# A change to a kernel

A Trainium2 kernel in raw Bass. Each change is traced through the code before it is run; then its result is given, and at the end why.

## The inputs

From the reference program:

~~~python
kernel_name = 'mk_macaron_d1_jaxref_r8_6e96cd'
~~~

The reference program's inputs, by name, type and shape:

~~~text
L0_attn_x: float32 [4, 1024, 256]
L0_attn_WQ: float32 [2048, 256]
L0_attn_bQ: float32 [2048]
L0_attn_WK: float32 [512, 256]
L0_attn_bK: float32 [512]
L0_attn_WV: float32 [512, 256]
L0_attn_bV: float32 [512]
L0_attn_proj: float32 [2048, 256]
L0_ffn_w_gate_router: float32 [8, 256]
L0_ffn_w_gate_proj: float32 [8, 96, 256]
L0_ffn_w_up_proj: float32 [8, 96, 256]
L0_ffn_w_down_proj: float32 [8, 256, 96]
~~~

## The kernel

This version passes the check below. Parts that the changes do not touch are left out, as marked.

~~~python
from contextlib import ExitStack
import numpy as np
import concourse.bass as bass
from concourse import mybir
F32 = mybir.dt.float32
F32R = mybir.dt.float32r
BF16 = mybir.dt.bfloat16
U32 = mybir.dt.uint32
ALU = mybir.AluOpType
ACT = mybir.ActivationFunctionType
AX = mybir.AxisListType
P = 128
B, T, D = 4, 1024, 256
KD = D // P
TILES = B * T // P
# ... lines 16 to 18 left out
CT = 4
CN = CT * P
CHUNKS = TILES // CT
HS, NH, NG = 128, 16, 4
R = NH // NG
QT = T // P
EPS = 1e-5
MASKED = -3.0e38
def need(eng, sem, value):
    if isinstance(value, int) and value <= 0:
        return
    eng.wait_ge(sem, value)
class Chain:
    def __init__(self, nc, eng, sem, base, spare):
        self.nc, self.eng, self.sem, self.base, self.spare, self.n = nc, eng, sem, base, spare, 0
    def link(self, ins):
        self.n += 1
        ins.then_inc(self.sem, 1)
    def settle(self):
        self.eng.wait_ge(self.sem, self.base + self.n)
    def settle_first(self):
        self.settle()
        self.nc.vector.memset(self.spare, 0.0)
def split_terms(hi_a, lo_a, hi_b, lo_b):
    return [(hi_a, hi_b), (hi_a, lo_b), (lo_a, hi_b)]
def as_f32(ap):
    return ap.bitcast(F32)
def prep_buffers(sb):
    return {
        "stats": sb("stats", [P, CT, 6]), "mv": sb("mv", [P, CT, 2]), "veps": sb("veps", [P, CT]),
        "rstd": sb("rstd", [P, CT]), "xn": sb("xn", [P, CT, D]),
        "xt_hi": sb("xt_hi", [P, 2, KD, CN], F32R), "xt_lo": sb("xt_lo", [P, 2, KD, CN], F32R),
        "lg_t": sb("lg_t", [2 * E, CN]), "lg": sb("lg", [P, CT, E]),
        "top": sb("top", [P, CT, 8]), "top_i": sb("top_i", [P, CT, 8], U32), "top_f": sb("top_f", [P, CT, 2]),
        "gap": sb("gap", [P, CT]), "th": sb("th", [P, CT]), "spare": sb("spare", [P, 1]),
        "prob": sb("prob", [P, CT, 2]), "one1": sb("one1", [P, CT, E]), "one2": sb("one2", [P, CT, E]),
        "wtok": sb("wtok", [P, CT, E]), "wsp": sb("wsp", [P, CT, 2, E], F32R),
# ... lines 56 to 62 stand in the diff
        self.stats_done, self.rstd_done, self.xn_done = sem("stats_done"), sem("rstd_done"), sem("xn_done")
        self.xt_made, self.xt_hi_done, self.xt_lo_done = sem("xt_made"), sem("xt_hi_done"), sem("xt_lo_done")
# ... lines 65 to 71 stand in the diff
        nc.gpsimd.tensor_tensor(buf["veps"][:, :], buf["mv"][:, :, 1], self.consts["eps"][:, :],
                                ALU.add).then_inc(self.pstep, 1)
        pool.wait_ge(self.pstep, c + 1)
        nc.gpsimd.tensor_tensor(buf["rstd"][:, :], buf["veps"][:, :], self.consts["mhalf"][:, :],
                                ALU.pow).then_inc(self.rstd_done, 1)
    def xt_high(self, act, c, par, k, bank):
        act.wait_ge(self.xt_made, KD * c + k + 1)
        self.nc.scalar.activation(self.buf["xt_hi"][:, par, k, :], bank, ACT.Copy).then_inc(self.xt_hi_done, 1)
    def logits_out(self, act, c, bank):
        act.wait_ge(self.lg_made, c + 1)
        self.nc.scalar.activation(self.buf["lg_t"][:, :], bank[0:2 * E, :], ACT.Copy).then_inc(self.lg_t_done, 1)
    def tanh(self, act, c):
        act.wait_ge(self.gap_done, c + 1)
        self.nc.scalar.activation(self.buf["th"][:, :], self.buf["gap"][:, :], ACT.Tanh, scale=0.5).then_inc(self.th_done, 1)
    def weights_out(self, act, c, par, bank):
        act.wait_ge(self.wt_made, c + 1)
        self.nc.scalar.activation(self.buf["wt"][:, par, :], bank[0:2 * E, :], ACT.Copy).then_inc(self.wt_done, 1)
    def statistics(self, dve, c):
# ... lines 90 to 96 stand in the diff
        for k in range(CT):
            last = nc.vector.bn_aggr(buf["mv"][:, k, :], buf["stats"][:, k, :])
        last.then_inc(self.stats_done, 1)
    def normalise(self, dve, c):
        buf = self.buf
        dve.wait_ge(self.rstd_done, c + 1)
        need(dve, self.xt_made, KD * c)
        for k in range(CT):
            last = self.nc.vector.tensor_scalar(buf["xn"][:, k, :], self.x[:, c * CT + k, :], buf["mv"][:, k, 0:1],
                                                buf["rstd"][:, k:k + 1], ALU.subtract, ALU.mult)
        last.then_inc(self.xn_done, 1)
    def xt_low(self, dve, c, par, k, bank):
        dve.wait_ge(self.xt_hi_done, KD * c + k + 1)
        self.nc.vector.tensor_tensor(self.buf["xt_lo"][:, par, k, :], bank, as_f32(self.buf["xt_hi"][:, par, k, :]),
                                     ALU.subtract).then_inc(self.xt_lo_done, 1)
# ... lines 112 to 118 stand in the diff
        for k in range(CT):
            chain.link(nc.vector.max(top[:, k, :], lg[:, k, :]))
        chain.settle()
        nc.vector.tensor_tensor(buf["gap"][:, :], top[:, :, 0], top[:, :, 1], ALU.subtract).then_inc(self.gap_done, 1)
        for k in range(CT):
            last = nc.vector.max_index(top_i[:, k, :], top[:, k, :], lg[:, k, :])
        chain.link(last)
        chain.settle()
        chain.link(nc.vector.tensor_copy(buf["top_f"][:, :, :], top_i[:, :, 0:2]))
        chain.settle()
        i8 = self.consts["iota"][:, :].rearrange("p (k e) -> p k e", e=E)
        for r in range(2):
# ... lines 131 to 141 stand in the diff
        chain.settle()
        nc.vector.tensor_tensor(one1[:, :, :], one1[:, :, :], prob[:, :, 0:1].broadcast_to([P, CT, E]), ALU.mult)
        chain.link(nc.vector.tensor_tensor(one2[:, :, :], one2[:, :, :],
                                           prob[:, :, 1:2].broadcast_to([P, CT, E]), ALU.mult))
        chain.settle()
        chain.link(nc.vector.tensor_tensor(wtok[:, :, :], one1[:, :, :], one2[:, :, :], ALU.add))
# ... lines 148 to 154 stand in the diff
        pe.wait_ge(self.xn_done, c + 1)
        if k > 0:
            pe.wait_ge(self.xt_lo_done, KD * c + k)
        for t in range(CT):
            last = self.nc.tensor.transpose(bank[:, t * P:(t + 1) * P], self.buf["xn"][:, t, k * P:(k + 1) * P],
                                            self.consts["ident"][:, :])
        last.then_inc(self.xt_made, 1)
    def logits(self, pe, c, par, bank):
        pe.wait_ge(self.xt_lo_done, KD * (c + 1))
        terms = [(k, self.buf[xt]) for xt in ("xt_hi", "xt_lo") for k in range(KD)]
        for i, (k, xt) in enumerate(terms):
            last = self.nc.tensor.matmul(bank[0:2 * E, :], self.w["rt"][:, k, :], xt[:, par, k, :],
                                         start=i == 0, stop=i == len(terms) - 1)
        last.then_inc(self.lg_made, 1)
    def logits_by_token(self, pe, c, bank):
        pe.wait_ge(self.lg_t_done, c + 1)
        for t in range(CT):
            last = self.nc.tensor.matmul(bank[:, t * E:(t + 1) * E], self.buf["lg_t"][:, t * P:(t + 1) * P],
                                         self.consts["pair"][:, :], start=True, stop=True)
        last.then_inc(self.lg_tok_made, 1)
    def weights_by_feature(self, pe, c, bank):
        pe.wait_ge(self.wsp_done, c + 1)
        for t in range(CT):
            last = self.nc.tensor.transpose(bank[0:2 * E, t * P:(t + 1) * P],
                                            as_f32(self.buf["wsp"][:, t, :, :]).rearrange("p a e -> p (a e)"),
                                            self.consts["ident"][:, :])
        last.then_inc(self.wt_made, 1)
def moe_phase(nc, name, x, consts, w, banks, prep, load=None, store=None, fold=None, after=None):
    put_off = fold is None
    ident, sel, pair, iota = consts["ident"], consts["sel"], consts["pair"], consts["iota"]
    with ExitStack() as ctx:
        def sb(n, shape, dt=F32):
            return ctx.enter_context(nc.sbuf_tensor(f"{name}_{n}", shape, dt))
        def sem(n):
            return ctx.enter_context(nc.semaphore(f"{name}_{n}"))
# ... lines 190 to 198 left out
        gate_made, up_made, wb_made = sem("gate_made"), sem("up_made"), sem("wb_made")
        silu_done, gu_done, hid_done = sem("silu_done"), sem("gu_done"), sem("hid_done")
        hi_done, lo_done = sem("hi_done"), sem("lo_done")
        dn_made, dn_free = sem("dn_made"), sem("dn_free")
        block = ctx.enter_context(nc.Block())
        if load is not None:
# ... lines 205 to 209 left out
            gu_in, dn_in, small_in = sem("gu_in"), sem("dn_in"), sem("small_in")
            id_in, wsplit = sem("id_in"), sem("wsplit")
            att_in, folded, rep_in = sem("att_in"), sem("folded"), [sem("wq_rep_in"), sem("proj_rep_in")]
            repeats = [raw_gu[:, :, :].rearrange("p k n -> p (k n)")[:, r * NG * D:(r + 1) * NG * D] for r in range(R - 1)]
            GU_READY, RT_READY, DN_READY = 2, 5, 7
        if load is not None or store is not None:
            @block.sync
            def _(sp):
                if load is not None:
                    sp.dma_start(ident[:, :], load["ident"]).then_inc(id_in, 16)
                    for c in range(CHUNKS):
                        sp.dma_start(x[:, c * CT:(c + 1) * CT, :], load["x"][:, c * CT:(c + 1) * CT, :]).then_inc(x_in, 16)
                        sp.wait_ge(x_in, 16 * (c + 1))
                    for n in ("ident_b", "mask_b"):
                        sp.dma_start(consts[n][:, :], load[n]).then_inc(att_in, 16)
# ... lines 225 to 232 left out
                if store is not None:
                    stores = [(c * CT, CT) for c in range(CHUNKS - 1)] + [(t, 1) for t in range(TILES - CT, TILES)]
                    for t, n in stores:
                        sp.wait_ge(dn_free, t + n + 2)
                        sp.dma_start(store["out"][:, t:t + n, :], x[:, t:t + n, :]).then_inc(store["sem"], 16)
                    sp.wait_ge(store["sem"], 16 * len(stores))
        @block.gpsimd
        def _(pool):
# ... lines 241 to 247 stand in the diff
                for i, total in enumerate((load["attn"]["wq"][0], load["attn"]["proj"][0])):
                    flat = total.rearrange("p g d -> p (g d)")
                    pool.wait_ge(rep_in[i], 16 * (R - 1))
                    for r in range(R - 1):
                        nc.gpsimd.tensor_tensor(flat, flat, repeats[r], ALU.add).then_inc(folded, 1)
                        pool.wait_ge(folded, i * (R - 1) + r + 1)
                bq = load["attn"]["bq"][0]
                for r in range(1, R):
                    nc.gpsimd.tensor_tensor(bq[:, 0, :], bq[:, 0, :], bq[:, r, :], ALU.add).then_inc(folded, 1)
                    pool.wait_ge(folded, 2 * (R - 1) + r)
                after.rstd_of(pool, 0)
        @block.scalar
        def _(act):
            if load is not None:
# ... lines 262 to 268 left out
                act.dma_start(consts["eps"][:, :], load["eps"]).then_inc(small_in, 16)
                act.dma_start(consts["mhalf"][:, :], load["mhalf"]).then_inc(small_in, 16)
# ... lines 271 to 311 left out
            chunk(CHUNKS - 1, 1, True)
# ... lines 313 to 315 left out
        def _(dve):
            if load is not None:
                def split(src, dst_hi, dst_lo, count):
                    nc.vector.tensor_copy(dst_hi, src).then_inc(wsplit, 1)
                    dve.wait_ge(wsplit, count + 1)
                    nc.vector.tensor_tensor(dst_lo, src, as_f32(dst_hi), ALU.subtract).then_inc(wsplit, 1)
            def gate_up(c, fb):
# ... lines 323 to 325 left out
                nc.vector.tensor_tensor(gu[:, fb % 2, :], sg[:, fb % 2, :], up_ps[fb % 2], ALU.mult).then_inc(gu_done, 1)
            def weigh(c, fb):
# ... lines 328 to 330 left out
                nc.vector.tensor_tensor(hid[:, fb % 2, :], gu[:, fb % 2, :], wb_ps, ALU.mult).then_inc(hid_done, 1)
            def low(c, par, fb):
                n = c * FB + fb
                dve.wait_ge(hi_done, n + 1)
                nc.vector.tensor_tensor(h_lo[:, par, fb, :], hid[:, fb % 2, :], as_f32(h_hi[:, par, fb, :]),
                                        ALU.subtract).then_inc(lo_done, 1)
            def residual(c, k):
                dve.wait_ge(dn_made, CT * c + k + 1)
# ... lines 339 to 351 stand in the diff
                weigh(c, 1)
                low(c, par, 1)
                for k in range(CT):
                    if not first and not (put_off and last and k >= CT - KD):
                        residual(c - 1, k)
                    if not last and k < KD:
                        prep.xt_low(dve, c + 1, 1 - par, k, misc_ps)
# ... lines 359 to 363 left out
                if not last:
                    prep.top_two(dve, c + 1, misc_ps)
# ... lines 366 to 368 left out
                if not last:
                    prep.token_weights(dve, c + 1)
# ... lines 371 to 373 left out
            nc.vector.memset(prep.buf["spare"][:, :], 0.0).then_inc(dn_free, 2)
            if load is not None:
                prep.statistics(dve, 0)
                prep.normalise(dve, 0)
                dve.wait_ge(gu_in, 16 * 2 * KD)
                split(raw_gu[:, :, :], w["gu_hi"][:, :, :], w["gu_lo"][:, :, :], 0)
                dve.wait_ge(small_in, 16 * 6)
                split(raw_rt[:, :, :], w["rt"][:, :, 0:E], w["rt"][:, :, E:2 * E], 2)
# ... lines 382 to 387 stand in the diff
                split(raw_dn[:, :, :], w["dn_hi"][:, :, :], w["dn_lo"][:, :, :], 5)
            chunk(0, 0, True, False)
            with dve.Fori(0, (CHUNKS - 2) // 2) as j:
                chunk(2 * j + 1, 1, False, False)
                chunk(2 * j + 2, 0, False, False)
            chunk(CHUNKS - 1, 1, False, True)
            low(CHUNKS - 1, 1, FB - 1)
            if fold is not None:
                after.statistics(dve, 0)
                fold.dve(dve)
                after.normalise(dve, 0)
            else:
                for k in range(CT - KD, CT):
                    residual(CHUNKS - 2, k)
            for k in range(CT):
                residual(CHUNKS - 1, k)
        @block.tensor
        def _(pe):
# ... lines 406 to 411 left out
            def gate(c, par, fb):
                need(pe, silu_done, c * FB + fb - 1)
# ... lines 414 to 478 left out
class Fold:
    VW = D + 2
    def __init__(self, nc, aw, banks, sb, sem):
        self.nc, self.aw, self.banks = nc, aw, banks
        VW = self.VW
# ... lines 484 to 486 left out
        self.y_bias, self.v_bias = sb("y_bias", [P, KD]), sb("v_bias", [P, D + 1])
        self.made, self.high, self.pad = sem("fold_made"), sem("fold_high"), sem("fold_pad")
    def pe(self, pe, used):
        def group(out, pairs):
            for n, (a, b) in enumerate(pairs):
                last = self.nc.tensor.matmul(out, a, b, start=n == 0, stop=n == len(pairs) - 1)
            return last
# ... lines 494 to 509 left out
        group(s1[:, D:D + 1], [(bq[:, 0, g:g + 1].broadcast_to([P, P]), bk[:, g:g + 1]) for g in gs]).then_inc(self.made, 1)
    def act(self, act):
# ... lines 512 to 517 left out
        copy(self.b_f[:, :, 0:D], s0[:, :, 0:D], ACT.Copy, scale=HS ** -0.5).then_inc(self.high, 1)
        copy(self.b_f[:, :, D:D + 1], s0[:, :, D:D + 1], ACT.Copy).then_inc(self.high, 1)
# ... lines 520 to 522 left out
    def dve(self, dve):
# ... lines 524 to 526 left out
        vector.memset(self.b_f[:, :, D + 1:], 0.0).then_inc(self.pad, 1)
        dve.wait_ge(self.high, 1)
        vector.tensor_tensor(self.a_lo[:, :, :], q3, as_f32(self.a_hi[:, :, :]), ALU.subtract)
        dve.wait_ge(self.made, 3)
        vector.tensor_copy(self.y_bias[:, :], s1[:, D + 1:D + 1 + KD])
        vector.tensor_scalar(self.v_bias[:, 0:D], s1[:, 0:D], HS ** -0.5, None, ALU.mult)
        vector.tensor_copy(self.v_bias[:, D:D + 1], s1[:, D:D + 1])
        dve.wait_ge(self.high, 4)
        vector.tensor_tensor(self.b_lo[:, :, :], self.b_f[:, :, :], as_f32(self.b_hi[:, :, :]), ALU.subtract)
def attention_phase(nc, x, consts, fold, banks, first, prep):
    ident = consts["ident"]
    STEPS = B * QT
    AHEAD = CT
    VW = fold.VW
    RING = (QT + AHEAD) // CT
    VR = QT + 2
    a_hi, a_lo, b_hi, b_lo, y_bias, v_bias = fold.a_hi, fold.a_lo, fold.b_hi, fold.b_lo, fold.y_bias, fold.v_bias
    groups = [(i + CT) // CT for i in range(QT)]
    GROUPS = sum(groups)
    def group0(g):
        return g // QT * GROUPS + sum(groups[:g % QT])
    def place(t):
        return t // CT % RING, slice(t % CT * P, (t % CT + 1) * P)
    with ExitStack() as ctx:
        def sb(n, shape, dt=F32):
            return ctx.enter_context(nc.sbuf_tensor(f"att_{n}", shape, dt))
# ... lines 553 to 578 stand in the diff
        v_made, shift_done, v_f_done, v_hi_done, v_done = (sem(n) for n in ("v_made", "shift_done", "v_f_done", "v_hi_done", "v_done"))
        s_made, max_done, bias_done, exp_done = sem("s_made"), sem("max_done"), sem("bias_done"), sem("exp_done")
        pt_made, pt_hi_done, pt_lo_done = sem("pt_made"), sem("pt_hi_done"), sem("pt_lo_done")
        inv_done, pv_made, x_done = sem("inv_done"), sem("pv_made"), sem("x_done")
# ... lines 583 to 597 stand in the diff
                four, cols = place(t)
                act.wait_ge(t_made, t - CT + 1)
                nc.scalar.activation(xt_hi[:, four, :, cols], t_ps(t).rearrange("p (k c) -> p k c", k=KD),
                                     ACT.Copy).then_inc(xt_hi_done, 1)
# ... lines 602 to 608 stand in the diff
                act.wait_ge(v_f_done, t + 1)
                nc.scalar.activation(v_hi[:, t % VR, :], v_f[:, t % 2, :], ACT.Copy).then_inc(v_hi_done, 1)
            def exps(g):
                n = (g % QT + 1) * P
                act.wait_ge(bias_done, g + 1)
                need(act, inv_done, g - 1)
                nc.scalar.activation(prob[:, g % 2, 0:n], s_ps[g % 2][:, 0:n], ACT.Exp, bias=bias[:, g % 2:g % 2 + 1],
                                     accum_out=total[:, g % 2:g % 2 + 1]).then_inc(exp_done, 1)
            def pt_high(g, r):
                k = min(CT, g % QT + 1 - r * CT)
                G = group0(g) + r
                act.wait_ge(pt_made, G + 1)
                nc.scalar.activation(pt_hi[:, r * CT:r * CT + k, :].rearrange("p k c -> p (k c)"),
                                     pt_ps[G % 2][:, 0:k * P], ACT.Copy).then_inc(pt_hi_done, 1)
            first.xt_high(act, 0, 0, 0, pt_ps[0][:, :])
            first.xt_high(act, 0, 0, 1, pt_ps[1][:, :])
            y_high(0)
# ... lines 626 to 663 stand in the diff
                nc.vector.tensor_tensor(xt_lo[:, four, :, cols], t_ps(t).rearrange("p (k c) -> p k c", k=KD),
                                        as_f32(xt_hi[:, four, :, cols]), ALU.subtract).then_inc(xt_lo_done, 1)
# ... lines 666 to 684 stand in the diff
                nc.vector.tensor_reduce(neg_max[:, g % 2:g % 2 + 1], s_ps[g % 2][:, 0:(i + 1) * P], AX.X, ALU.max,
                                        negate=True).then_inc(max_done, 1)
# ... lines 687 to 693 stand in the diff
                k = min(CT, g % QT + 1 - r * CT)
                G = group0(g) + r
                dve.wait_ge(pt_hi_done, G + 1)
                blocks = slice(r * CT, r * CT + k)
                nc.vector.tensor_tensor(pt_lo[:, blocks, :].rearrange("p k c -> p (k c)"), pt_ps[G % 2][:, 0:k * P],
                                        as_f32(pt_hi[:, blocks, :]).rearrange("p k c -> p (k c)"),
                                        ALU.subtract).then_inc(pt_lo_done, 1)
            def inverse(g):
                dve.wait_ge(exp_done, g + 1)
                nc.vector.reciprocal(inv[:, g % 2:g % 2 + 1], total[:, g % 2:g % 2 + 1]).then_inc(inv_done, 1)
            def residual(g):
                dve.wait_ge(pv_made, g + 1)
                dve.wait_ge(inv_done, g + 1)
                nc.vector.scalar_tensor_tensor(x[:, g, :], pv_ps, inv[:, g % 2:g % 2 + 1], x[:, g, :],
                                               ALU.mult, ALU.add).then_inc(x_done, 1)
# ... lines 709 to 754 stand in the diff
                for n, (a, b) in enumerate(pairs):
# ... lines 756 to 793 stand in the diff
                    width = min(CN, max(n - c0, 2 * P))
                    four, _ = place(g - i + c0 // P)
                    pairs = [(a[:, g // 2 % 2, k, here], t[:, four, k, 0:width])
                             for a, t in split_terms(yt_hi, yt_lo, xt_hi, xt_lo) for k in range(KD)]
                    for m, (q, keys) in enumerate(pairs):
                        nc.tensor.matmul(s_ps[g % 2][:, c0:c0 + width], q, keys, start=m == 0, stop=False,
                                         skip_group_check=True)
                last = nc.tensor.matmul(s_ps[g % 2][:, n - P:n], consts["ident_b"][:, :], consts["mask_b"][:, :],
                                        start=False, stop=True, skip_group_check=True)
                last.then_inc(s_made, 1)
            def prob_transposes(g):
                i = g % QT
                pe.wait_ge(exp_done, g + 1)
                for r in range(groups[i]):
                    G = group0(g) + r
                    need(pe, pt_lo_done, G - 1)
# ... lines 810 to 813 left out
            def values(g):
                i = g % QT
                need(pe, x_done, g)
                pe.wait_ge(v_done, g + 1)
                pe.wait_ge(pt_lo_done, group0(g) + groups[i])
                start = g - i
                pairs = [(p[:, k, :], w[:, (start + k) % VR, :])
                         for k in range(i + 1) for p, w in split_terms(pt_hi, pt_lo, v_hi, v_lo)]
                group(pv_ps, pairs).then_inc(pv_made, 1)
            for k in range(KD):
                for t in range(CT):
                    last = nc.tensor.transpose(pt_ps[k][:, t * P:(t + 1) * P], first.buf["xn"][:, t, k * P:(k + 1) * P],
                                               ident[:, :])
                last.then_inc(first.xt_made, 1)
            pe.wait_ge(first.xt_lo_done, KD)
# ... lines 829 to 856 stand in the diff
            return ctx.enter_context(nc.sbuf_tensor(n, shape, dt))
        x = sb("x", [P, TILES, D])
        consts = {
# ... lines 860 to 863 left out
            "mhalf": sb("mhalf", [P, CT]),
            "eps": sb("eps", [P, CT]),
            "ident_b": sb("ident_b", [P, P], BF16), "mask_b": sb("mask_b", [P, P], BF16),
        }
        w = {
            "gu_hi": sb("gu_hi", [P, KD, 2 * F], F32R), "gu_lo": sb("gu_lo", [P, KD, 2 * F], F32R),
            "dn_hi": sb("dn_hi", [P, FB, D], F32R), "dn_lo": sb("dn_lo", [P, FB, D], F32R),
            "rt": sb("rt", [P, KD, 2 * E], F32R),
        }
        aw = {
            "wq": sb("wq", [P, NG, D]), "wk": sb("wk", [P, NG, D]), "wv": sb("wv", [P, NG, D]),
            "proj": sb("proj", [P, NG, D]),
# ... lines 876 to 895 left out
        banks = {
# ... lines 897 to 899 left out
        def sem(n):
            return ctx.enter_context(nc.semaphore(n))
        buf = prep_buffers(sb)
        fold = Fold(nc, aw, banks, sb, sem)
        moe1_prep, first, moe2_prep = (Prep(nc, x, consts, w, buf, lambda s, n=n: sem(f"{n}_{s}"), x_in)
                                       for n, x_in in (("prep1", sem("x_in")), ("first", None), ("prep2", None)))
# ... lines 906 to 908 left out
        moe_phase(nc, "moe2", x, consts, w, banks, moe2_prep, store={"out": out_t, "sem": sem("stored")})
# ... lines 910 to 944 left out
~~~

## The check

Each version is built for the chip and then run in the instruction-level simulator with its race detector on. The run must end, and the outputs must be finite and agree with the reference within bounds. A version can fail by a data race, a semaphore race, a deadlock, NaN or inf, wrong values, a read of memory that it has not written, or a refusal by the build. The simulator fills memory that was never written with NaN and refuses most reads of bytes that still belong to an earlier tile.

## Change 1, to the kernel above

~~~diff
--- before.py
+++ after.py
@@ -56,7 +56,8 @@
         "wt": sb("wt", [2 * E, 2, CN], F32R),
     }
 class Prep:
-    VSTEPS = 16
+    VSTEPS = 12
+    TOP_VSTEPS = 8
     def __init__(self, nc, x, consts, w, buf, sem, x_in=None):
         self.nc, self.x, self.consts, self.w, self.x_in = nc, x, consts, w, x_in
         self.buf = buf
@@ -65,7 +66,7 @@
         self.lg_made, self.lg_t_done, self.lg_tok_made = sem("lg_made"), sem("lg_t_done"), sem("lg_tok_made")
         self.gap_done, self.th_done, self.wsp_done = sem("gap_done"), sem("th_done"), sem("wsp_done")
         self.wt_made, self.wt_done = sem("wt_made"), sem("wt_done")
-        self.vstep, self.pstep = sem("vstep"), sem("pstep")
+        self.statstep, self.vstep, self.pstep = sem("statstep"), sem("vstep"), sem("pstep")
     def rstd_of(self, pool, c):
         nc, buf = self.nc, self.buf
         pool.wait_ge(self.stats_done, c + 1)
@@ -90,7 +91,7 @@
         nc, buf = self.nc, self.buf
         if self.x_in is not None:
             dve.wait_ge(self.x_in, 16 * (c + 1))
-        chain = Chain(nc, dve, self.vstep, self.VSTEPS * c, buf["spare"][:, :])
+        chain = Chain(nc, dve, self.statstep, CT * c, buf["spare"][:, :])
         for k in range(CT):
             chain.link(nc.vector.bn_stats(buf["stats"][:, k, :], self.x[:, c * CT + k, :]))
         chain.settle_first()
@@ -112,7 +113,7 @@
     def top_two(self, dve, c, bank):
         nc, buf = self.nc, self.buf
         lg, top, top_i = buf["lg"], buf["top"], buf["top_i"]
-        chain = Chain(nc, dve, self.vstep, self.VSTEPS * c + CT, buf["spare"][:, :])
+        chain = Chain(nc, dve, self.vstep, self.VSTEPS * c, buf["spare"][:, :])
         dve.wait_ge(self.lg_tok_made, c + 1)
         chain.link(nc.vector.tensor_copy(lg[:, :, :], bank[:, 0:CT * E].rearrange("p (k e) -> p k e", e=E)))
         chain.settle_first()
@@ -131,11 +132,11 @@
             last = nc.vector.tensor_tensor(buf[f"one{r + 1}"][:, :, :], i8,
                                            buf["top_f"][:, :, r:r + 1].broadcast_to([P, CT, E]), ALU.is_equal)
         chain.link(last)
-        assert CT + chain.n == 12
+        assert chain.n == self.TOP_VSTEPS
     def token_weights(self, dve, c):
         nc, buf = self.nc, self.buf
         prob, one1, one2, wtok, wsp = (buf[n] for n in ("prob", "one1", "one2", "wtok", "wsp"))
-        chain = Chain(nc, dve, self.vstep, self.VSTEPS * c + 12, buf["spare"][:, :])
+        chain = Chain(nc, dve, self.vstep, self.VSTEPS * c + self.TOP_VSTEPS, buf["spare"][:, :])
         dve.wait_ge(self.th_done, c + 1)
         nc.vector.tensor_scalar(prob[:, :, 0], buf["th"][:, :], 0.25, 0.25, ALU.mult, ALU.add)
         chain.link(nc.vector.tensor_scalar(prob[:, :, 1], buf["th"][:, :], -0.25, 0.25, ALU.mult, ALU.add))
@@ -148,7 +149,7 @@
         chain.settle()
         chain.link(nc.vector.tensor_copy(wsp[:, :, 0, :], wtok[:, :, :]))
         chain.settle()
-        assert 12 + chain.n == self.VSTEPS
+        assert self.TOP_VSTEPS + chain.n == self.VSTEPS
         nc.vector.tensor_tensor(wsp[:, :, 1, :], wtok[:, :, :], as_f32(wsp[:, :, 0, :]),
                                 ALU.subtract).then_inc(self.wsp_done, 1)
     def transposes(self, pe, c, k, bank):
@@ -241,7 +242,8 @@
             if load is not None:
                 pool.wait_ge(small_in, 16 * 6)
                 prep.rstd_of(pool, 0)
-            with pool.Fori(1, CHUNKS) as c:
+                prep.rstd_of(pool, 1)
+            with pool.Fori(2, CHUNKS) as c:
                 prep.rstd_of(pool, c)
             if load is not None:
                 pool.wait_ge(att_in, 16 * 9)
@@ -339,13 +341,13 @@
                 nc.vector.tensor_tensor(x[:, c * CT + k, :], dn_ps[k % 2][:, 0:D], x[:, c * CT + k, :],
                                         ALU.add).then_inc(dn_free, 1)
             def chunk(c, par, first, last):
-                if not last:
+                if not last and not first:
                     prep.statistics(dve, c + 1)
                 gate_up(c, 0)
                 if not first:
                     low(c - 1, 1 - par, FB - 1)
                 weigh(c, 0)
-                if not last:
+                if not last and not first:
                     prep.normalise(dve, c + 1)
                 gate_up(c, 1)
                 low(c, par, 0)
@@ -382,6 +384,8 @@
                 nc.vector.tensor_copy(sel[:, :, :], raw_sel[:, :, :]).then_inc(wsplit, 1)
                 prep.xt_low(dve, 0, 0, 0, misc_ps)
                 prep.xt_low(dve, 0, 0, 1, banks["q"][0][:, :])
+                prep.statistics(dve, 1)
+                prep.normalise(dve, 1)
                 prep.top_two(dve, 0, misc_ps)
                 prep.token_weights(dve, 0)
                 dve.wait_ge(dn_in, 16)
@@ -553,26 +557,29 @@
         def sem(n):
             return ctx.enter_context(nc.semaphore(f"att_{n}"))
         stats, mv = sb("stats", [P, 2, 6]), sb("mv", [P, 2, 2])
-        veps, rstd = sb("veps", [P, 2]), sb("rstd", [P, 2])
+        veps, rstd = sb("veps", [P, 1]), sb("rstd", [P, 1])
         xn = sb("xn", [P, 2, D])
         xt_hi, xt_lo = sb("xt_hi", [P, RING, KD, CN], F32R), sb("xt_lo", [P, RING, KD, CN], F32R)
         yt_hi, yt_lo = sb("yt_hi", [P, 2, KD, 2 * P], F32R), sb("yt_lo", [P, 2, KD, 2 * P], F32R)
         v_f = sb("v_f", [P, 2, D])
         v_hi, v_lo = sb("v_hi", [P, VR, D], F32R), sb("v_lo", [P, VR, D], F32R)
-        shift = sb("shift", [P, 2])
+        shift = sb("shift", [P, STEPS])
         neg_max, bias = sb("neg_max", [P, 2]), sb("bias", [P, 2])
         prob = sb("prob", [P, 2, T])
         total, inv = sb("total", [P, 2]), sb("inv", [P, 2])
         pt_hi, pt_lo = sb("pt_hi", [P, QT, P], F32R), sb("pt_lo", [P, QT, P], F32R)
         first.buf = {**first.buf, "xt_hi": xt_hi, "xt_lo": xt_lo}
         s_ps, pt_ps = banks["s"], banks["q"][0:2]
-        pv_ps, vy_ps = banks["q"][2][:, 0:D], banks["q"][3]
-        def shares_bank(t):
-            return (t - AHEAD) % QT >= CT
+        pv_ps = banks["q"][2][:, 0:D]
+        v_ps = banks["q"][3]
+        def before_ps(g):
+            return s_ps[(g + 1) % 2][:, CN:]
         def t_ps(t):
-            return vy_ps[:, 0:D] if shares_bank(t) else s_ps[(t - AHEAD) % 2][:, CN:CN + D]
-        prep_bank = vy_ps[:, :]
-        stats_made, stats_done, rstd_done, xn_done = (sem(n) for n in ("stats_made", "stats_done", "rstd_done", "xn_done"))
+            return (v_ps if (t - AHEAD) % 2 else before_ps(t - AHEAD))[:, 0:D]
+        def y_ps(p, m):
+            return before_ps(2 * p - 1)[:, m * 2 * P:(m + 1) * 2 * P]
+        prep_bank = v_ps[:, :]
+        stats_made, stats_done, xn_done = sem("stats_made"), sem("stats_done"), sem("xn_done")
         pstep = sem("pstep")
         t_made, xt_hi_done, xt_lo_done = sem("t_made"), sem("xt_hi_done"), sem("xt_lo_done")
         y_made, y_hi_done, y_lo_done = sem("y_made"), sem("y_hi_done"), sem("y_lo_done")
@@ -583,15 +590,29 @@
         block = ctx.enter_context(nc.Block())
         @block.gpsimd
         def _(pool):
-            for n in range(STEPS - CT):
+            def normalise(t):
+                n = t - CT
                 pool.wait_ge(stats_done, n + 1)
-                need(pool, xn_done, n - 1)
-                nc.gpsimd.tensor_tensor(veps[:, n % 2:n % 2 + 1], mv[:, n % 2, 1:2], consts["eps"][:, 0:1],
-                                        ALU.add).then_inc(pstep, 1)
-                pool.wait_ge(pstep, n + 1)
-                nc.gpsimd.tensor_tensor(rstd[:, n % 2:n % 2 + 1], veps[:, n % 2:n % 2 + 1], consts["mhalf"][:, 0:1],
-                                        ALU.pow).then_inc(rstd_done, 1)
-            prep.rstd_of(pool, 0)
+                nc.gpsimd.tensor_tensor(veps[:, :], mv[:, n % 2, 1:2], consts["eps"][:, 0:1], ALU.add).then_inc(pstep, 1)
+                pool.wait_ge(pstep, 2 * n + 1)
+                nc.gpsimd.tensor_tensor(rstd[:, :], veps[:, :], consts["mhalf"][:, 0:1], ALU.pow).then_inc(pstep, 1)
+                pool.wait_ge(pstep, 2 * n + 2)
+                need(pool, t_made, n - 1)
+                nc.gpsimd.tensor_scalar(xn[:, n % 2, :], x[:, t, :], mv[:, n % 2, 0:1], rstd[:, :],
+                                        ALU.subtract, ALU.mult).then_inc(xn_done, 1)
+            def v_low(t):
+                pool.wait_ge(v_hi_done, t + 1)
+                nc.gpsimd.tensor_tensor(v_lo[:, t % VR, :], v_f[:, t % 2, :], as_f32(v_hi[:, t % VR, :]),
+                                        ALU.subtract).then_inc(v_done, 1)
+            normalise(CT)
+            v_low(0)
+            for g in range(STEPS - 1):
+                v_low(g + 1)
+                if g + AHEAD + 1 < STEPS:
+                    normalise(g + AHEAD + 1)
+                if g == STEPS - CT:
+                    prep.rstd_of(pool, 0)
+            prep.rstd_of(pool, 1)
         @block.scalar
         def _(act):
             def xt_high(t):
@@ -602,7 +623,7 @@
             def y_high(p):
                 act.wait_ge(y_made, p + 1)
                 for m in range(KD):
-                    last = nc.scalar.activation(yt_hi[:, p % 2, m, :], vy_ps[:, m * 2 * P:(m + 1) * 2 * P], ACT.Identity,
+                    last = nc.scalar.activation(yt_hi[:, p % 2, m, :], y_ps(p, m), ACT.Identity,
                                                 bias=y_bias[:, m:m + 1])
                 last.then_inc(y_hi_done, 1)
             def v_high(t):
@@ -626,38 +647,33 @@
             v_high(0)
             for g in range(STEPS + 1):
                 if g > 0:
-                    pt_high(g - 1, 0)
+                    for r in range(groups[(g - 1) % QT]):
+                        pt_high(g - 1, r)
                 if g + 1 < STEPS:
                     v_high(g + 1)
-                if g > 0 and groups[(g - 1) % QT] > 1:
-                    pt_high(g - 1, 1)
+                if g == STEPS - 2:
+                    prep.xt_high(act, 0, 0, 0, prep_bank)
+                if g == STEPS - 1:
+                    prep.logits_out(act, 0, prep_bank)
+                    prep.tanh(act, 0)
+                if g % 2 and g + 1 < STEPS:
+                    y_high((g + 1) // 2)
                 if g + AHEAD < STEPS:
                     xt_high(g + AHEAD)
-                if g == STEPS - 1:
-                    prep.logits_out(act, 0, prep_bank)
-                if g % 2 and g + 1 < STEPS:
-                    y_high((g + 1) // 2)
                 if g < STEPS:
                     exps(g)
                 if g == STEPS - 2:
-                    prep.xt_high(act, 0, 0, 0, prep_bank)
                     prep.xt_high(act, 0, 0, 1, prep_bank)
-            prep.tanh(act, 0)
-            prep.weights_out(act, 0, 0, prep_bank)
+                if g == STEPS - 1:
+                    prep.weights_out(act, 0, 0, prep_bank)
         @block.vector
         def _(dve):
             def statistics(t):
                 n = t - CT
-                need(dve, rstd_done, n - 1)
+                need(dve, xn_done, n - 1)
                 nc.vector.bn_stats(stats[:, n % 2, :], x[:, t, :]).then_inc(stats_made, 1)
                 dve.wait_ge(stats_made, n + 1)
                 nc.vector.bn_aggr(mv[:, n % 2, :], stats[:, n % 2, :]).then_inc(stats_done, 1)
-            def normalise(t):
-                n = t - CT
-                dve.wait_ge(rstd_done, n + 1)
-                need(dve, t_made, n - 1)
-                nc.vector.tensor_scalar(xn[:, n % 2, :], x[:, t, :], mv[:, n % 2, 0:1], rstd[:, n % 2:n % 2 + 1],
-                                        ALU.subtract, ALU.mult).then_inc(xn_done, 1)
             def xt_low(t):
                 four, cols = place(t)
                 dve.wait_ge(xt_hi_done, t - CT + 1)
@@ -666,19 +682,16 @@
             def y_low(p):
                 dve.wait_ge(y_hi_done, p + 1)
                 for m in range(KD):
-                    last = nc.vector.scalar_tensor_tensor(yt_lo[:, p % 2, m, :], vy_ps[:, m * 2 * P:(m + 1) * 2 * P],
+                    last = nc.vector.scalar_tensor_tensor(yt_lo[:, p % 2, m, :], y_ps(p, m),
                                                           y_bias[:, m:m + 1], as_f32(yt_hi[:, p % 2, m, :]),
                                                           ALU.add, ALU.subtract)
                 last.then_inc(y_lo_done, 1)
             def v_value(t):
                 dve.wait_ge(v_made, t + 1)
-                nc.vector.tensor_tensor(shift[:, t % 2:t % 2 + 1], vy_ps[:, D:D + 1], v_bias[:, D:D + 1],
+                need(dve, v_done, t - 1)
+                nc.vector.tensor_tensor(shift[:, t:t + 1], v_ps[:, D:D + 1], v_bias[:, D:D + 1],
                                         ALU.add).then_inc(shift_done, 1)
-                nc.vector.tensor_tensor(v_f[:, t % 2, :], vy_ps[:, 0:D], v_bias[:, 0:D], ALU.add).then_inc(v_f_done, 1)
-            def v_low(t):
-                dve.wait_ge(v_hi_done, t + 1)
-                nc.vector.tensor_tensor(v_lo[:, t % VR, :], v_f[:, t % 2, :], as_f32(v_hi[:, t % VR, :]),
-                                        ALU.subtract).then_inc(v_done, 1)
+                nc.vector.tensor_tensor(v_f[:, t % 2, :], v_ps[:, 0:D], v_bias[:, 0:D], ALU.add).then_inc(v_f_done, 1)
             def maximum(g):
                 i = g % QT
                 dve.wait_ge(s_made, g + 1)
@@ -687,7 +700,7 @@
             def exp_bias(g):
                 dve.wait_ge(max_done, g + 1)
                 dve.wait_ge(shift_done, g + 1)
-                c = shift[:, g % 2:g % 2 + 1]
+                c = shift[:, g:g + 1]
                 nc.vector.tensor_scalar(bias[:, g % 2:g % 2 + 1], neg_max[:, g % 2:g % 2 + 1], c, c,
                                         ALU.subtract, ALU.add).then_inc(bias_done, 1)
             def pt_low(g, r):
@@ -709,46 +722,41 @@
             statistics(CT)
             first.xt_low(dve, 0, 0, 0, pt_ps[0][:, :])
             first.xt_low(dve, 0, 0, 1, pt_ps[1][:, :])
-            normalise(CT)
             y_low(0)
             v_value(0)
-            v_low(0)
             for g in range(STEPS + 1):
-                ahead = g + AHEAD + 1
-                if ahead < STEPS:
-                    statistics(ahead)
-                if g == STEPS - CT:
-                    prep.statistics(dve, 0)
                 if g + 1 < STEPS:
                     v_value(g + 1)
                 if g > 0:
-                    pt_low(g - 1, 0)
-                    if groups[(g - 1) % QT] > 1:
-                        pt_low(g - 1, 1)
+                    for r in range(groups[(g - 1) % QT]):
+                        pt_low(g - 1, r)
+                if g + AHEAD + 1 < STEPS:
+                    statistics(g + AHEAD + 1)
+                if g == STEPS - CT:
+                    prep.statistics(dve, 0)
+                if g == STEPS - CT + 1:
+                    prep.normalise(dve, 0)
+                if g == STEPS - 2:
+                    prep.xt_low(dve, 0, 0, 0, prep_bank)
+                    prep.statistics(dve, 1)
+                if g == STEPS - 1:
+                    prep.top_two(dve, 0, prep_bank)
+                    prep.token_weights(dve, 0)
+                if g % 2 and g + 1 < STEPS:
+                    y_low((g + 1) // 2)
                 if g + AHEAD < STEPS:
                     xt_low(g + AHEAD)
-                if g + 1 < STEPS:
-                    v_low(g + 1)
-                if ahead < STEPS:
-                    normalise(ahead)
                 if g < STEPS:
                     maximum(g)
                     exp_bias(g)
-                if g == STEPS - CT + 1:
-                    prep.normalise(dve, 0)
                 if g > 0:
                     inverse(g - 1)
-                if g % 2 and g + 1 < STEPS:
-                    y_low((g + 1) // 2)
                 if g == STEPS - 2:
-                    prep.xt_low(dve, 0, 0, 0, prep_bank)
-                if g == STEPS - 1:
-                    prep.top_two(dve, 0, prep_bank)
+                    prep.xt_low(dve, 0, 0, 1, prep_bank)
                 if g > 0:
                     residual(g - 1)
-                if g == STEPS - 2:
-                    prep.xt_low(dve, 0, 0, 1, prep_bank)
-            prep.token_weights(dve, 0)
+                if g == STEPS - 1:
+                    prep.normalise(dve, 1)
         @block.tensor
         def _(pe):
             def group(out, pairs):
@@ -756,38 +764,37 @@
                     last = nc.tensor.matmul(out, a, b, start=n == 0, stop=n == len(pairs) - 1)
                 return last
             def transposes(t):
-                n = t - CT
-                if shares_bank(t):
-                    pe.wait_ge(v_f_done, t - AHEAD + 2)
+                n, g = t - CT, t - AHEAD
+                if g % 2:
+                    pe.wait_ge(v_f_done, g + 2)
                 else:
-                    need(pe, exp_done, t - AHEAD - 1)
+                    need(pe, exp_done, g)
                 pe.wait_ge(xn_done, n + 1)
                 for k in range(KD):
                     last = nc.tensor.transpose(t_ps(t)[:, k * P:(k + 1) * P], xn[:, n % 2, k * P:(k + 1) * P], ident[:, :])
                 last.then_inc(t_made, 1)
             def y(p):
-                if p > 0:
-                    pe.wait_ge(v_f_done, 2 * p + 1)
-                    pe.wait_ge(xt_lo_done, min(2 * p, STEPS - CT))
+                need(pe, exp_done, 2 * p - 1)
+                need(pe, xt_lo_done, 2 * p + 2 - CT)
                 four, _ = place(2 * p)
                 cols = slice(2 * p % CT * P, (2 * p % CT + 2) * P)
                 for m in range(KD):
                     pairs = [(a[:, k, m * P:(m + 1) * P], t[:, four, k, cols])
                              for a, t in split_terms(a_hi, a_lo, xt_hi, xt_lo) for k in range(KD)]
-                    last = group(vy_ps[:, m * 2 * P:(m + 1) * 2 * P], pairs)
+                    last = group(y_ps(p, m), pairs)
                 last.then_inc(y_made, 1)
             def v(t):
                 four, cols = place(t)
-                pe.wait_ge(y_lo_done, max(1, (t + 1) // 2))
                 need(pe, v_f_done, t)
-                need(pe, xt_lo_done, min(t - 1, STEPS - CT))
+                need(pe, xt_lo_done, min((t - 1) // 2 * 2, STEPS - CT))
                 pairs = [(a[:, four, k, cols], w[:, k, :])
                          for a, w in split_terms(xt_hi, xt_lo, b_hi, b_lo) for k in range(KD)]
-                group(vy_ps[:, 0:VW], pairs).then_inc(v_made, 1)
+                group(v_ps[:, 0:VW], pairs).then_inc(v_made, 1)
             def scores(g):
                 i = g % QT
                 need(pe, exp_done, g - 1)
                 pe.wait_ge(y_lo_done, g // 2 + 1)
+                need(pe, xt_lo_done, min(g, STEPS - CT))
                 n = (i + 1) * P
                 here = slice(i % 2 * P, (i % 2 + 1) * P)
                 for c0 in range(0, n, CN):
@@ -829,28 +836,29 @@
             y(0)
             v(0)
             for g in range(STEPS + 1):
+                if g == STEPS - 1:
+                    prep.logits(pe, 0, 0, prep_bank)
                 if g + 1 < STEPS:
                     v(g + 1)
                 if g > 0:
                     prob_transposes(g - 1)
-                if g + AHEAD < STEPS:
-                    transposes(g + AHEAD)
-                if g == STEPS - 1:
-                    prep.logits(pe, 0, 0, prep_bank)
-                if g < STEPS:
-                    scores(g)
                 if g == STEPS - 1:
                     prep.logits_by_token(pe, 0, prep_bank)
                 if g % 2 and g + 1 < STEPS:
                     y((g + 1) // 2)
+                if g + AHEAD < STEPS:
+                    transposes(g + AHEAD)
                 if g == STEPS - 2:
                     pe.wait_ge(v_f_done, STEPS)
                     prep.transposes(pe, 0, 0, prep_bank)
+                if g < STEPS:
+                    scores(g)
+                if g == STEPS - 2:
+                    prep.transposes(pe, 0, 1, prep_bank)
+                if g == STEPS - 1:
+                    prep.weights_by_feature(pe, 0, prep_bank)
                 if g > 0:
                     values(g - 1)
-                if g == STEPS - 2:
-                    prep.transposes(pe, 0, 1, prep_bank)
-            prep.weights_by_feature(pe, 0, prep_bank)
 def build(nc, a, out):
     with ExitStack() as ctx:
         def sb(n, shape, dt=F32):
~~~

### Trace

1. The hunks in order.
- `VSTEPS` goes 16 to 12 and `TOP_VSTEPS = 8` is new. Semaphore `statstep` is new in each Prep, and the chain bases move.
- moe pool: `rstd_of(pool, 1)` leaves the loop, which becomes `Fori(2, CHUNKS)`.
- moe `chunk`: statistics and normalise are skipped in the first chunk. In the load path chunk 1 is prepared before `top_two`.
- Attention buffers: `veps`, `rstd` become [P,1], `shift` becomes [P,STEPS]. `t_ps` and `y_ps` are placed anew in PSUM.
- Attention Pool takes over `normalise` and `v_low`. The ACT, DVE and PE orders change, with new waits in `transposes`, `y`, `v`, `scores`, `v_value`.

2. Chain counts. `statistics` links 4 `bn_stats`, base `CT * c`. `top_two` links copy 1, max 4, max_index 1, top_f 1, one-hot 1, making 8. `token_weights` links prob, one2, wtok, wsp, making 4, so 12 = `VSTEPS`. Both asserts hold. `statstep` is separate from `vstep`, so statistics(1) ahead of top_two(0) disturbs no count.

3. Is chunk 1 prepared exactly once for each MoE? moe1: DVE runs statistics(1), normalise(1) in the load path, and Pool runs rstd 0, 1, then 2..7. moe2: attention runs statistics(1) at g=30, normalise(1) at g=31, and Pool `rstd_of(pool, 1)` at the end. The first chunk skips, and chunk 1 prepares c=2. In moe1, normalise(1) needs `xt_made` 2, already met by the two `xt_low` calls before it, so `xn` is free. In attention `transposes(pe, 0, 1)` at g=30 gives that 2. `mv` is rewritten by statistics(1) only after normalise(0) at g=29, and Pool's read of it preceded `rstd_done` 1. Each is prepared once.

4. `before_ps`: with STEPS=32, s_ps tiles are 1024 wide and the upper half is one bank. `y(p)` runs at g=2p-1 in s_ps[0] upper. Its last reader is exps(2p-2) at the latest, and `need(pe, exp_done, 2 * p - 1)` covers it; maximum precedes that exp through `bias_done`. The next writer is scores(2p) at the earliest, which waits `y_lo_done` p+1, and y_low follows y_high. For p=1: g=1, exp_done 1, then scores(2) waits 2. For p=15: g=29, exp_done 29, then scores(30) waits 16. Ordered.

5. `transposes` at even g uses s_ps[1] upper. exps(g-1) must be done: `need(pe, exp_done, g)`. The next writer is scores(g+1) at the earliest, waiting `min(g + 1, 28)` on `xt_lo_done`; token g+4 makes the count g+1. For g=4 the token is 8, its count is 5, and scores(5) waits 5. For g=26 the token is 30, its count is 27, and scores(27) waits 27. Exact.

6. At odd g the transposes use v_ps. They wait `v_f_done` g+2, that is v_value(g+1). The next writer v(g+2) waits `(t - 1) // 2 * 2` = g+1, which is token g+4. For even t the wait is t-2, covering the transposes two trips back. The last is g=27, count 28, met by v(29). At g=30 the PE waits `v_f_done` 32 before `prep.transposes`. v(t) also needs its own token, count t-3, which is below t-2. Dropping the `y_lo_done` wait from `v` is consistent, because y has left that bank.

7. The Pool's own buffers. In `normalise`, `pstep` reaches 2n+1 then 2n+2, and both read-after-write pairs are waited. `xn[n%2]` waits `t_made` n-1, which is transposes n-2. `mv[n%2]` is protected by DVE's `need(dve, xn_done, n - 1)`. Question: does `pow(n)` overwrite the single `rstd` while `tensor_scalar(n-1)` reads it? Between them the Pool waits for add(n), a later Pool instruction. The Trainium skill (GPSIMD reference) lets a core start N+1 only when its share of N is finished, and each core owns the same 16 partitions in every one of these instructions. The overwrite therefore follows the read in each core.

8. v path. `v_f[t%2]` is rewritten after `v_done` t-1, that is v_low(t-2), itself after v_high(t-2). `v_hi`/`v_lo` slot t%10 with t=g+1 displaces token g-9. The latest possible reader is values(g-2), issued on PE before v(g+1), and matmuls complete in program order. `shift[:, g]` has one column per step and `shift_done` g+1 is awaited. Operands on Pool (`x`, `mv`, `v_f`, `v_hi`) are all SBUF, so the ban on PSUM there is respected. `v_lo` keeps its F32R dtype; the Trainium skill does not say anything against that output on this engine.

9. xt ring of 12: token g+4 displaces g-8, last needed by scores(g-1), issued before transposes(g+4). yt slot p%2 was last read by scores(2p-3), before y(p). scores(g) with i=4 reads tokens g and g+1, and the wait `min(g, 28)` covers up to g+3.

10. Deadlock, steady trip g=10. PE transposes(14) needs xn_done 11, normalise(14), Pool trip 9. That needs t_made 9 (PE trip 8) and stats_done 11 (DVE trip 9). DVE v_value(11) needs v_done 10, v_low(9), Pool trip 8. DVE statistics(15) needs xn_done 10, Pool trip 8. All lie in earlier trips. First trip: normalise(4) and v_low(0) precede the Pool loop and are fed by statistics(4) and v_high(0).

11. Final trips. g=30: PE transposes k=0, then ACT xt_high 0, DVE xt_low 0, scores(30), maximum, exps(30), PE transposes k=1, ACT xt_high 1, DVE xt_low 1. Residual(29) comes after, and values(29) does not wait on it. g=31: logits, v_ps read by logits_out after pt_high(30,*). PE prob_transposes(30) issues before `logits_by_token`, and DVE pt_low(30) before top_two. gap, tanh, token_weights, scores(31), weights_by_feature, exps(31), weights_out follow without a cycle. weights_out is ACT's last use there. Normalise(1) waits on the Pool's final rstd_of, which depends only on v_low(31) and statistics(1) of g=30. g=32 leaves pt_low(31), inverse and residual.

12. Space and semaphores: `shift` grows by 120 bytes and the semaphores by net two; growth is small.

13. Weighing: no count came out short. The riskiest new access is the even-g transpose into s_ps[1] upper, closed by `need(pe, exp_done, g)` and the new `need(pe, xt_lo_done, min(g, STEPS - CT))` in `scores`. The remaining doubt is the single `rstd` on Pool and the legality of the moved Pool instructions. The forecast is a pass.

Verdict before the run: it passes the check (chance of passing: 84 in 100).

### Result

The version passed the check.

## Why change 1 passed

A near version failed with a data race:

~~~text
RaceCondition: Single-core race (core 0)
WRITE(att_shift) without proper synchronization with prior op READ(att_shift) which is DVE instruction #506, but this WRITE is only synchronized with DVE instructions through #505.
[cut]
~~~

From that version to this one:

~~~diff
--- before.py
+++ after.py
@@ -564,5 +564,5 @@
         v_f = sb("v_f", [P, 2, D])
         v_hi, v_lo = sb("v_hi", [P, VR, D], F32R), sb("v_lo", [P, VR, D], F32R)
-        shift = sb("shift", [P, 2])
+        shift = sb("shift", [P, STEPS])
         neg_max, bias = sb("neg_max", [P, 2]), sb("bias", [P, 2])
         prob = sb("prob", [P, 2, T])
@@ -611,6 +611,7 @@
                 if g + AHEAD + 1 < STEPS:
                     normalise(g + AHEAD + 1)
-            for c in range(2):
-                prep.rstd_of(pool, c)
+                if g == STEPS - CT:
+                    prep.rstd_of(pool, 0)
+            prep.rstd_of(pool, 1)
         @block.scalar
         def _(act):
@@ -689,5 +690,5 @@
                 dve.wait_ge(v_made, t + 1)
                 need(dve, v_done, t - 1)
-                nc.vector.tensor_tensor(shift[:, t % 2:t % 2 + 1], v_ps[:, D:D + 1], v_bias[:, D:D + 1],
+                nc.vector.tensor_tensor(shift[:, t:t + 1], v_ps[:, D:D + 1], v_bias[:, D:D + 1],
                                         ALU.add).then_inc(shift_done, 1)
                 nc.vector.tensor_tensor(v_f[:, t % 2, :], v_ps[:, 0:D], v_bias[:, 0:D], ALU.add).then_inc(v_f_done, 1)
@@ -700,5 +701,5 @@
                 dve.wait_ge(max_done, g + 1)
                 dve.wait_ge(shift_done, g + 1)
-                c = shift[:, g % 2:g % 2 + 1]
+                c = shift[:, g:g + 1]
                 nc.vector.tensor_scalar(bias[:, g % 2:g % 2 + 1], neg_max[:, g % 2:g % 2 + 1], c, c,
                                         ALU.subtract, ALU.add).then_inc(bias_done, 1)
~~~

The new order could most easily have broken at `shift`. DVE trip 1 now opens with `v_value(2)`, just after `exp_bias(0)` ended trip 0. With two columns it would overwrite column 0, which `exp_bias(0)` reads.

Later trips are covered: `residual(g - 1)` waits for `inv_done`, which `inverse(g - 1)` raises after `exp_bias(g)`. Trip 0 runs neither. `v_made` 3, `v_done` 1 and PE's `v_f_done` 2 do not imply that `exp_bias(0)` has finished.

The message fits: #506 is likely `exp_bias(0)`, and #505 likely `maximum(0)`, reached through `max_done`. The rule is the message's: a same-engine write needs synchronization with the earlier read.

In the kernel before the change, `statistics(ahead)` opened trip 1, and its wait on `stats_made` covered that read. `sb("shift", [P, STEPS])` with `shift[:, t:t + 1]` and `c = shift[:, g:g + 1]` writes each column once, so nothing is overwritten.

The near version also held a cycle (not run): `prep.normalise(dve, 0)` at DVE trip 29 needs `rstd_of(pool, 0)`, placed after a Pool loop whose `v_low(31)` needs `v_value(31)` at DVE trip 30. The passing version issues it at `g == STEPS - CT`, 28.

The trace in hindsight. Step 8 decided the real hazard: "one column per step and `shift_done` g+1 is awaited" removes the overwrite. It did not work out that two columns would race in trip 1 only.

Step 13 ranked the even-trip transpose as riskiest; its waits recount correctly, for g=26 token 30 gives count 27 and `scores(27)` waits 27. Step 11 traced the Pool's final `rstd_of` but not why `rstd_of(pool, 0)` must come inside the Pool loop, before `v_low(31)`.

The pass settles for the checker the doubts on the single `rstd` and the moved Pool instructions; the chip is not settled. Step 4's bank halves rest on bank shapes in left-out lines.

To carry over. When a reordering moves a same-engine self-wait later, check the first trip, where guarded calls are skipped, for an overwrite that this wait had ordered behind a read. When work moves to another engine, check that a producer placed after its loop is not needed by a consumer which that loop still depends on.
